# A change to a kernel

A Trainium2 kernel in raw Bass. Each change is traced through the code before it is run; then its result is given, and at the end why.

## The inputs

From the reference program:

~~~python
kernel_name = 'mk_xattn_ffn_d1_seqx_r4_4b1ec3'
~~~

The reference program's inputs, by name, type and shape:

~~~text
x: float32 [4, 512, 512]
ctx_512: float32 [4, 512, 128]
L0_xattn_Wq: float32 [128, 128]
L0_xattn_Wk: float32 [128, 128]
L0_xattn_gamma_raw: float32 []
L0_ffn_gate_w: float32 [8, 512]
L0_ffn_w1: float32 [8, 512, 352]
L0_ffn_w3: float32 [8, 512, 352]
L0_ffn_w2: float32 [8, 352, 512]
L0_ffn_sw1: float32 [512, 704]
L0_ffn_sw3: float32 [512, 704]
L0_ffn_sw2: float32 [704, 512]
~~~

## The kernel

This version passes the check below.

~~~python
from contextlib import ExitStack
import concourse.bass as bass
from concourse import mybir
ALU = mybir.AluOpType
ACT = mybir.ActivationFunctionType
F32 = mybir.dt.float32
BF16 = mybir.dt.bfloat16
I32 = mybir.dt.int32
AX = mybir.AxisListType
P = 128
B, N, DM = 4, 512, 512
DC = 128
HEADS, DH = 4, 32
TOPK_KEEP = int(N * 0.3)
NT = N // P
KC = DM // P
TT = B * NT
E, FI = 8, 352
FS = 2 * FI
SC = -(-FS // P)
FC = -(-FI // P)
SLOTS = 2
PAIRS = TT * P * SLOTS
ET = (PAIRS + E * (P - 1)) // P
HALVINGS = 24
LN_EPS = 1e-5
SIM_SCALE = 1.0 / (float(DH) ** 0.5 * HEADS)
def landed(j, par):
    return 8 * (j + 2 - par)
def chunk_rows(width, c):
    return min(P, width - c * P)
def build(nc, x, ctxt, wq, wk, gamma, gate_w, w1, w3, w2, sw1, sw3, sw2, out, z_dram, res_dram, y_dram):
    with ExitStack() as stack:
        def sb(name, shape, dt=F32):
            return stack.enter_context(nc.sbuf_tensor(name, shape, dt))
        def sem(name):
            return stack.enter_context(nc.semaphore(name))
        w1_sb = sb("w1_sb", [P, E * KC * FI])
        w3_sb = sb("w3_sb", [P, E * KC * FI])
        w2_sb = sb("w2_sb", [P, E * FC * DM])
        sw1_sb = sb("sw1_sb", [P, KC, FS])
        sw3_sb = sb("sw3_sb", [P, KC, FS])
        sw2_sb = sb("sw2_sb", [P, SC, DM])
        w1_v = w1_sb[:].rearrange("p (e k i) -> p e k i", e=E, k=KC)
        w3_v = w3_sb[:].rearrange("p (e k i) -> p e k i", e=E, k=KC)
        w2_v = w2_sb[:].rearrange("p (e c n) -> p e c n", e=E, c=FC)
        def over_w2(at, width):
            return w2_sb[:, at:at + width]
        x1 = [over_w2(i * NT * DM, NT * DM).rearrange("p (t n) -> p t n", t=NT) for i in range(2)]
        hgs = over_w2(2 * NT * DM, SC * N).rearrange("p (c n) -> p c n", c=SC)
        z = over_w2(2 * NT * DM + SC * N, NT * DM).rearrange("p (t n) -> p t n", t=NT)
        zT1 = over_w2(3 * NT * DM + SC * N, KC * N).rearrange("p (k n) -> p k n", k=KC)
        room = sb("room", [P, 8 * 1024])
        def in_room(at, width):
            return room[:, at:at + width]
        S = in_room(0, NT * N).rearrange("p (t n) -> p t n", t=NT)
        A = in_room(NT * N, NT * N).rearrange("p (t n) -> p t n", t=NT)
        zT0 = in_room(2 * NT * N, KC * N).rearrange("p (k n) -> p k n", k=KC)
        c_in = in_room(3 * NT * N, NT * DC).rearrange("p (t d) -> p t d", t=NT)
        cT = in_room(3 * NT * N + N, N)
        qT = in_room(3 * NT * N + 2 * N, N)
        kT = in_room(3 * NT * N + 3 * N, N)
        zT = [zT0, zT1]
        zg = [in_room(i * DM, DM) for i in range(2)]
        zgT = [in_room((2 + i) * DM, DM).rearrange("p (k n) -> p k n", k=KC) for i in range(2)]
        ysb = [in_room((4 + i) * DM, DM) for i in range(2)]
        esil = [in_room(6 * DM + i * FI, FI) for i in range(2)]
        ehg = [in_room(6 * DM + (2 + i) * FI, FI) for i in range(2)]
        hgT = [in_room(6 * DM + 4 * FI + i * FC * P, FC * P).rearrange("p (c n) -> p c n", c=FC) for i in range(2)]
        row0 = w1_sb[:, 0:TT * DM].rearrange("p (t n) -> p t n", t=TT)
        row1 = w3_sb[:, 0:TT * DM].rearrange("p (t n) -> p t n", t=TT)
        res = w2_sb[:, 0:TT * DM].rearrange("p (t n) -> p t n", t=TT)
        ident = sb("ident", [P, P])
        wqk = sw2_sb[:, 0, 0:2 * DC].rearrange("p (a d) -> p a d", a=2)
        wT = sb("wT", [P, 2, DC])
        gw_in = sw2_sb[0:E, 1, :]
        gwT = sb("gwT", [P, KC, E])
        ssil = over_w2(4 * NT * DM + SC * N, N)
        junk = sb("junk", [P, 2, N], mybir.dt.uint8)
        gam = sb("gam", [P, 4])
        pows = sb("pows", [P, HALVINGS + 1])
        wtab = sb("wtab", [P, HALVINGS + 1])
        big = sb("big", [P, 1])
        tD = sb("tD", [P, NT])
        cnt = sb("cnt", [P, NT])
        okc = sb("okc", [P, NT])
        thr = sb("thr", [P, NT])
        st1 = sb("st1", [P, NT, 6])
        mv1 = sb("mv1", [P, NT, 2])
        mv2 = sb("mv2", [P, NT, 2])
        sc1 = sb("sc1", [P, 3, NT])
        sc2 = sb("sc2", [P, 3, NT])
        mhalf = sb("mhalf", [P, NT])
        lg = sb("lg", [P, TT, E])
        ps = stack.enter_context(nc.psum_tensor("ps", [P, 8, 512], F32))
        def bank(i):
            return ps[:, i, :]
        sems = {}
        def sm(name):
            if name not in sems:
                sems[name] = sem(name)
            return sems[name]
        tables = 6 * DM + 4 * FI + 2 * FC * P
        rt = in_room(tables, 6 * TT * E).rearrange("p (a n) -> p a n", a=6)
        iota_e = sb("iota_e", [P, E])
        spare = 4 * NT * DM + SC * N + N
        iota_q = over_w2(spare, P)
        tri = over_w2(spare + P, P)
        ones = over_w2(spare + 2 * P, P)
        iota_j = over_w2(spare + 3 * P, ET)
        tok = sb("tok", [P, TT])
        r16 = sb("r16", [P, 12, TT])
        etab = sb("etab", [P, ET], I32)
        posi = sb("posi", [P, SLOTS, TT], I32)
        tables += 6 * TT * E
        qoh = [in_room(tables + i * P, P) for i in range(2)]
        joh = [in_room(tables + 2 * P + i * ET, ET) for i in range(2)]
        tables += 2 * P + 2 * ET
        e8 = in_room(tables, 6 * E).rearrange("p (a e) -> p a e", a=6)
        tables += 6 * E
        qi, ji = [in_room(tables + i * SLOTS * TT, SLOTS * TT).bitcast(I32).rearrange("p (s t) -> p s t", s=SLOTS) for i in range(2)]
        tokid = sb("tokid", [P, ET], I32)
        gidx = [sb(f"gidx{i}", [P, 1], I32) for i in range(2)]
        consts = sm("consts")
        wload = sm("wload")
        block = stack.enter_context(nc.Block())
        INV_T = 2
        HG0 = 4
        EZ, EH, EHT, EY = 0, 1, 5, 6
        def store_res(sp, b):
            sp.wait_ge(sm("y_added"), NT * (b + 1))
            sp.dma_start(res_dram[b * N:(b + 1) * N].rearrange("(t p) n -> p t n", p=P), x1[b % 2]).then_inc(sm("res_out"), 16)
        @block.sync
        def _(sp):
            sp.dma_start(wqk[:, 0, :], wq[:]).then_inc(sm("wq_in"), 16)
            sp.dma_start(wqk[:, 1, :], wk[:]).then_inc(sm("wq_in"), 16)
            sp.dma_start(gw_in, gate_w[:]).then_inc(sm("wq_in"), 16)
            sp.dma_start(gam[:, 0:1], gamma[:].broadcast_to([P, 1])).then_inc(sm("gamma_in"), 16)
            def load_batch(b):
                if b >= 1:
                    sp.wait_ge(sm("ctx_turned"), b)
                sp.dma_start(c_in, ctxt[b].rearrange("(t p) d -> p t d", p=P)).then_inc(sm(f"ctx_in{b % 2}"), 16)
                if b >= 2:
                    sp.wait_ge(sm("res_out"), 16 * (b - 1))
                sp.dma_start(x1[b % 2], x[b].rearrange("(t p) n -> p t n", p=P)).then_inc(sm(f"x_in{b % 2}"), 16)
            load_batch(0)
            sp.dma_start(sw1_sb[:], sw1.rearrange("(k p) i -> p k i", p=P)).then_inc(sm("sw1_in"), 16)
            sp.dma_start(sw3_sb[:], sw3.rearrange("(k p) i -> p k i", p=P)).then_inc(sm("sw1_in"), 16)
            load_batch(1)
            sp.wait_ge(sm("w_turned"), 1)
            full = FS // P
            sp.dma_start(sw2_sb[:, 0:full, :], sw2[0:full * P].rearrange("(c p) n -> p c n", p=P)).then_inc(sm("sw2_in"), 16)
            sp.dma_start(sw2_sb[0:FS - full * P, full, :], sw2[full * P:FS]).then_inc(sm("sw2_in"), 16)
            for e in range(E):
                sp.dma_start(w1_v[:, e], w1[e].rearrange("(k p) i -> p k i", p=P)).then_inc(wload, 16)
                sp.dma_start(w3_v[:, e], w3[e].rearrange("(k p) i -> p k i", p=P)).then_inc(wload, 16)
            for b in range(B):
                sp.wait_ge(sm("z_done"), NT * (b + 1))
                sp.dma_start(z_dram[b * N:(b + 1) * N].rearrange("(t p) n -> p t n", p=P), z).then_inc(sm("z_out"), 16)
                if b >= 1:
                    store_res(sp, b - 1)
                    if b + 1 < B:
                        load_batch(b + 1)
            store_res(sp, B - 1)
            sp.wait_ge(sm("res_out"), 16 * B)
            sp.wait_ge(sm("z_out"), 16 * B)
            sp.wait_ge(sm("tokid_made"), 1)
            fullf = FI // P
            for e in range(E):
                sp.dma_start(w2_v[:, e, 0:fullf, :], w2[e, 0:fullf * P].rearrange("(c p) n -> p c n", p=P)).then_inc(sm("w2_in"), 16)
                sp.dma_start(w2_v[0:FI - fullf * P, e, fullf, :], w2[e, fullf * P:FI]).then_inc(sm("w2_in"), 16)
            def store_y(j, par):
                sp.wait_ge(sm("y_done"), j + 1)
                sp.dma_start(y_dram[bass.ds(j, 1)].rearrange("a p n -> (a p) n"), ysb[par]).then_inc(sm(f"y_out{par}"), 16)
            for j in range(5):
                store_y(j, j % 2)
            with sp.Fori(5, ET - 1, 2) as j:
                store_y(j, 1)
                store_y(j + 1, 0)
            sp.wait_ge(sm("y_done"), ET)
            sp.wait_ge(sm("res_out"), 16 * B)
            for t in range(TT):
                sp.dma_start(res[:, t, :], res_dram[t * P:(t + 1) * P]).then_inc(sm("res_in"), 16)
            for t in range(TT):
                sp.wait_ge(sm("sum_done"), 2 * t + 2)
                sp.dma_start(out[t * P:(t + 1) * P], res[:, t, :]).then_inc(sm("out_done"), 16)
            sp.wait_ge(sm("out_done"), 16 * TT)
        @block.gpsimd
        def _(gp):
            made = [0]
            def const(ins):
                ins.then_inc(consts, 1)
                made[0] += 1
                gp.wait_ge(consts, made[0])
            const(gp.memset(ones, 1.0))
            const(gp.memset(mhalf[:], -0.5))
            for i in range(HALVINGS + 1):
                const(gp.memset(pows[:, i:i + 1], 2.0 ** -i))
            const(gp.affine_select(out=ident[:], in_=ones, compare_op=ALU.is_equal, fill=0.0, base=0,
                                   pattern=[[-1, P]], channel_multiplier=1))
            gp.sem_inc(sm("ident_made"), 1)
            const(gp.affine_select(out=tri, in_=ones, compare_op=ALU.is_gt, fill=0.0, base=0,
                                   pattern=[[1, P]], channel_multiplier=-1))
            const(gp.iota(iota_q, pattern=[[1, P]], base=0, channel_multiplier=0, allow_small_or_imprecise_dtypes=True))
            const(gp.iota(iota_j, pattern=[[1, ET]], base=0, channel_multiplier=0, allow_small_or_imprecise_dtypes=True))
            const(gp.iota(iota_e[:], pattern=[[1, E]], base=0, channel_multiplier=0, allow_small_or_imprecise_dtypes=True))
            const(gp.iota(tok[:], pattern=[[P, TT]], base=0, channel_multiplier=1, allow_small_or_imprecise_dtypes=True))
            gp.sem_inc(sm("consts_made"), 1)
            step = sm("pool_step")
            steps = [0]
            def link(ins):
                ins.then_inc(step, 1)
                steps[0] += 1
                gp.wait_ge(step, steps[0])
            def blend(b):
                gp.wait_ge(sm("stats1"), NT * (b + 1))
                gp.wait_ge(sm("gamma_made"), 1)
                link(gp.tensor_scalar(sc1[:, 0, :], mv1[:, :, 1], LN_EPS, None, ALU.add))
                link(gp.tensor_tensor(sc1[:, 1, :], sc1[:, 0, :], mhalf[:], ALU.pow))
                link(gp.tensor_scalar(sc1[:, 0, :], sc1[:, 1, :], gam[:, 2:3], None, ALU.mult))
                link(gp.tensor_tensor(sc1[:, 1, :], sc1[:, 0, :], mv1[:, :, 0], ALU.mult))
                link(gp.tensor_scalar(sc1[:, 2, :], sc1[:, 1, :], -1.0, None, ALU.mult))
                link(gp.tensor_scalar(sc1[:, 0, :], sc1[:, 0, :], 1.0, None, ALU.add))
                for t in range(NT):
                    gp.tensor_scalar(x1[b % 2][:, t, :], x1[b % 2][:, t, :], sc1[:, 0, t:t + 1], sc1[:, 2, t:t + 1],
                                     ALU.mult, ALU.add).then_inc(sm("blended"), 1)
            def normed(b):
                gp.wait_ge(sm("stats2"), NT * (b + 1))
                link(gp.tensor_scalar(sc2[:, 0, :], mv2[:, :, 1], LN_EPS, None, ALU.add))
                link(gp.tensor_tensor(sc2[:, 1, :], sc2[:, 0, :], mhalf[:], ALU.pow))
                link(gp.tensor_tensor(sc2[:, 0, :], sc2[:, 1, :], mv2[:, :, 0], ALU.mult))
                link(gp.tensor_scalar(sc2[:, 2, :], sc2[:, 0, :], -1.0, None, ALU.mult))
                if b >= 1:
                    gp.wait_ge(sm("z_out"), 16 * b)
                    gp.wait_ge(sm("z_turned"), KC * b)
                for t in range(NT):
                    gp.tensor_scalar(z[:, t, :], x1[b % 2][:, t, :], sc2[:, 1, t:t + 1], sc2[:, 2, t:t + 1],
                                     ALU.mult, ALU.add).then_inc(sm("z_done"), 1)
            for b in range(B):
                blend(b)
                normed(b)
            gp.wait_ge(sm("z_out"), 16 * B)
            gp.wait_ge(sm("tokid_made"), 1)
            gp.wait_ge(sm("attn_idle"), 1)
            def gather(j, par, first):
                if not first:
                    gp.wait_ge(sm(f"gathered{par}"), landed(j - 2, par))
                    gp.sem_inc(sm("pool_pass"), 1)
                gp.tensor_copy(gidx[par][:], tokid[:, bass.ds(j, 1)]).then_inc(sm("gidx_made"), 1)
                if not first:
                    gp.wait_ge(sm("zg_turned"), j - 1)
                    gp.sem_inc(sm("pool_pass"), 1)
                gp.wait_ge(sm("gidx_made"), j + 1)
                gp.sem_inc(sm("pool_pass"), 1)
                gp.indirect_dma_start(out=zg[par], out_offset=None, in_=z_dram[:],
                                      in_offset=bass.IndirectOffsetOnAxis(ap=gidx[par][:], axis=0)).then_inc(sm(f"gathered{par}"), 16)
            for j in range(3):
                gather(j, j % 2, j < 2)
            with gp.Fori(3, ET - 1, 2) as j:
                gather(j, 1, False)
                gather(j + 1, 0, False)
            for par in range(2):
                gp.wait_ge(sm(f"y_out{par}"), landed(ET - 1 - (ET - 1 - par) % 2, par))
            gp.wait_ge(sm("e_up"), ET)
            for t in range(TT):
                for s, row in ((0, row0), (1, row1)):
                    gp.indirect_dma_start(out=row[:, t, :], out_offset=None, in_=y_dram.rearrange("j p n -> (j p) n"),
                                          in_offset=bass.IndirectOffsetOnAxis(ap=posi[:, s, t:t + 1], axis=0)).then_inc(sm(f"rows_in{t}"), 16)
        ACT_TILES = {True: 2, False: 3}
        def split_tiles(b):
            n = ACT_TILES[b == 0]
            return list(range(NT - n)), list(range(NT - n, NT))
        AT_STEP = [2, 4, 4, 4, 4, 3, 3]
        def halving_range(s):
            return range(sum(AT_STEP[:s]), sum(AT_STEP[:s + 1])) if s < len(AT_STEP) else []
        def counted(b, i):
            before = sum(len(split_tiles(c)[1]) for c in range(b)) * HALVINGS
            return before + (i + 1) * len(split_tiles(b)[1])
        @block.scalar
        def _(act):
            act.wait_ge(sm("gamma_in"), 16)
            act.activation(gam[:, 1:2], gam[:, 0:1], ACT.Tanh, scale=0.5).then_inc(sm("gamma_tanh"), 1)
            act.wait_ge(sm("w_psum"), 1)
            act.copy(wT[:], ps[:, 0, 0:2 * DC].rearrange("p (a d) -> p a d", a=2)).then_inc(sm("w_ev"), 1)
            act.copy(gwT[:], ps[:, 1, 0:KC * E].rearrange("p (k e) -> p k e", e=E)).then_inc(sm("w_ev"), 1)
            def project(b):
                act.wait_ge(sm("ctx_turned"), b + 1)
                if b:
                    act.wait_ge(sm("qk_made"), 2 * b)
                act.copy(cT, bank(0)).then_inc(sm("cT_done"), 1)
                act.wait_ge(sm("qk_made"), 2 * b + 1)
                if b:
                    act.wait_ge(sm("sim_made"), NT * b)
                act.copy(qT, bank(1)).then_inc(sm("qk_done"), 1)
                act.wait_ge(sm("qk_made"), 2 * b + 2)
                act.copy(kT, bank(2)).then_inc(sm("qk_done"), 1)
                for t in range(NT):
                    act.wait_ge(sm("sim_made"), NT * b + t + 1)
                    if b:
                        act.wait_ge(sm("masked"), NT * b)
                    act.activation(S[:, t, :], bank((t + 3) % 4), ACT.Identity, scale=SIM_SCALE).then_inc(sm("sim_done"), 1)
                act.wait_ge(sm("sim_done"), NT * (b + 1))
                if b:
                    act.wait_ge(sm("a_turned"), NT * b)
                for t in range(NT):
                    act.activation(A[:, t, :], S[:, t, :], ACT.Tanh, scale=0.5).then_inc(sm("tanh_done"), 1)
            def count(b, i):
                act.wait_ge(sm("tA_set"), HALVINGS * b + i + 1)
                for t in split_tiles(b)[1]:
                    act.activation(bank(t), S[:, t, :], ACT.Sign, bias=tD[:, t:t + 1], scale=-1.0,
                                   accum_out=cnt[:, t:t + 1]).then_inc(sm("counted"), 1)
            def turn_z(b):
                for k in range(KC):
                    act.wait_ge(sm("z_turned"), KC * b + k + 1)
                    if b >= 2:
                        act.wait_ge(sm("s_up"), SC * (b - 1))
                    act.copy(zT[b % 2][:, k, :], bank(k)).then_inc(sm("zT_done"), 1)
            def silu(b, c):
                m = chunk_rows(FS, c)
                g = SC * b + c
                act.wait_ge(sm("s_up"), g + 1)
                if g >= 1:
                    act.wait_ge(sm("hg_done"), g)
                act.activation(ssil[0:m], bank(HG0 + 2 * (c % 2))[0:m], ACT.Silu).then_inc(sm("silu_done"), 1)
            project(0)
            for i in range(HALVINGS):
                count(0, i)
            turn_z(0)
            for b in range(B):
                if b + 1 < B:
                    project(b + 1)
                for s in range(SC + NT):
                    if s < SC:
                        silu(b, s)
                    if b + 1 < B:
                        for i in halving_range(s):
                            count(b + 1, i)
                    elif s == 0:
                        act.wait_ge(sm("lg_shifted"), 1)
                        act.activation(rt[:, 1, :], rt[:, 0, :], ACT.Exp).then_inc(sm("lg_exp"), 1)
                if b + 1 < B:
                    turn_z(b + 1)
            def silu_e(j, par):
                act.wait_ge(sm("e_up"), j + 1)
                act.activation(esil[par], bank(EH + 2 * par)[:, 0:FI], ACT.Silu).then_inc(sm("e_silu"), 1)
            def zg_ev(j, par):
                act.wait_ge(sm("zg_turned"), j + 1)
                act.copy(zgT[par], bank(EZ).rearrange("p (k n) -> p k n", k=KC)).then_inc(sm("zgT_done"), 1)
            def hgT_ev(j, par):
                act.wait_ge(sm("e_hturned"), j + 1)
                act.copy(hgT[par][:, 0:FC - 1, :], bank(EHT)[:, 0:(FC - 1) * P].rearrange("p (c n) -> p c n", n=P)).then_inc(sm("hgT_done"), 1)
                last = chunk_rows(FI, FC - 1)
                act.copy(hgT[par][0:last, FC - 1, :], bank(EHT)[0:last, (FC - 1) * P:FC * P]).then_inc(sm("hgT_done"), 1)
            def e_step(s, par, lo=True):
                if not isinstance(s, int) or s < ET:
                    if not isinstance(s, int) or s >= 2:
                        act.wait_ge(sm("e_hg"), s - 1)
                    silu_e(s, par)
                if not isinstance(s, int) or s + 1 < ET:
                    if not isinstance(s, int) or s >= 1:
                        act.wait_ge(sm("e_up"), s)
                    zg_ev(s + 1, 1 - par)
                if not isinstance(s, int) or 1 <= s <= ET:
                    if not isinstance(s, int) or s >= 3:
                        act.wait_ge(sm("e_down"), s - 2)
                    hgT_ev(s - 1, 1 - par)
            zg_ev(0, 0)
            for s in range(5):
                e_step(s, s % 2)
            with act.Fori(5, ET - 2, 2) as s:
                e_step(s, 1)
                e_step(s + 1, 0)
            for s in range(ET - 2, ET + 2):
                e_step(s, s % 2)
        @block.vector
        def _(dve):
            step = sm("dve_step")
            steps = [0]
            def link(ins):
                ins.then_inc(step, 1)
                steps[0] += 1
                dve.wait_ge(step, steps[0])
            def follow(ins):
                ins.then_inc(step, 1)
                steps[0] += 1
            def settle():
                dve.wait_ge(step, steps[0])
            dve.wait_ge(sm("gamma_tanh"), 1)
            link(dve.tensor_scalar(gam[:, 2:3], gam[:, 1:2], -0.5, 0.5, ALU.mult, ALU.add))
            dve.tensor_scalar(gam[:, 3:4], gam[:, 1:2], 0.125, 0.125, ALU.mult, ALU.add).then_inc(sm("gamma_made"), 1)
            def stats1(b):
                dve.wait_ge(sm(f"x_in{b % 2}"), 16 * (b // 2 + 1))
                for t in range(NT):
                    link(dve.bn_stats(st1[:, t, :], x1[b % 2][:, t, :]))
                    dve.bn_aggr(mv1[:, t, :], st1[:, t, :]).then_inc(sm("stats1"), 1)
            def open_range(b):
                dve.wait_ge(sm("sim_done"), NT * (b + 1))
                dve.wait_ge(sm("consts_made"), 1)
                link(dve.tensor_reduce(big[:], S, AX.XY, ALU.max, apply_absolute_value=True))
                link(dve.tensor_scalar(big[:].bitcast(I32), big[:].bitcast(I32), 0x7F800000, None, ALU.bitwise_and))
                link(dve.tensor_scalar(wtab[:], pows[:], big[:, 0:1], 2.0, ALU.mult, ALU.mult))
                dve.memset(tD[:], 0.0).then_inc(sm("t_zero"), 1)
                dve.wait_ge(sm("t_zero"), b + 1)
                dve.sem_inc(sm("tA_set"), 1)
            def halve(b, i):
                dt, at = split_tiles(b)
                for t in dt:
                    follow(dve.tensor_scalar(junk[:, t, :], S[:, t, :], tD[:, t:t + 1], None, ALU.is_ge, ALU.add,
                                             accum_out=cnt[:, t:t + 1]))
                settle()
                d = slice(dt[0], dt[-1] + 1)
                a = slice(at[0], at[-1] + 1)
                link(dve.tensor_scalar(okc[:, d], cnt[:, d], float(TOPK_KEEP), -0.5, ALU.is_ge, ALU.add))
                link(dve.scalar_tensor_tensor(tD[:, d], okc[:, d], wtab[:, i:i + 1], tD[:, d], ALU.mult, ALU.add))
                dve.wait_ge(sm("counted"), counted(b, i))
                link(dve.tensor_scalar(okc[:, a], cnt[:, a], float(N - 2 * TOPK_KEEP), -0.5, ALU.is_le, ALU.add))
                ins = dve.scalar_tensor_tensor(tD[:, a], okc[:, a], wtab[:, i:i + 1], tD[:, a], ALU.mult, ALU.add)
                if i + 1 < HALVINGS:
                    ins.then_inc(sm("tA_set"), 1)
                else:
                    link(ins)
            def mask(b):
                link(dve.tensor_scalar(thr[:], tD[:], wtab[:, HALVINGS:HALVINGS + 1], None, ALU.subtract))
                for t in range(NT):
                    link(dve.tensor_scalar(S[:, t, :], S[:, t, :], thr[:, t:t + 1], None, ALU.is_ge))
                    dve.wait_ge(sm("tanh_done"), NT * b + t + 1)
                    dve.scalar_tensor_tensor(A[:, t, :], A[:, t, :], 1.0, S[:, t, :], ALU.add, ALU.mult).then_inc(sm("masked"), 1)
                dve.wait_ge(sm("masked"), NT * (b + 1))
                for t in range(NT):
                    dve.wait_ge(sm("blended"), NT * b + t + 1)
                    follow(dve.scalar_tensor_tensor(x1[b % 2][:, t, :], A[:, t, :], gam[:, 3:4], x1[b % 2][:, t, :], ALU.mult, ALU.add))
                settle()
            def join(b):
                for t in range(NT):
                    dve.wait_ge(sm("a_turned"), NT * b + t + 1)
                    dve.scalar_tensor_tensor(x1[b % 2][:, t, :], bank(t), gam[:, 3:4], x1[b % 2][:, t, :], ALU.mult, ALU.add).then_inc(sm("joined"), 1)
                for t in range(NT):
                    dve.wait_ge(sm("joined"), NT * b + t + 1)
                    link(dve.bn_stats(st1[:, t, :], x1[b % 2][:, t, :]))
                    dve.bn_aggr(mv2[:, t, :], st1[:, t, :]).then_inc(sm("stats2"), 1)
            def logits(b):
                dve.wait_ge(sm("lg_made"), b + 1)
                dve.tensor_copy(lg[:, b * NT:(b + 1) * NT, :], bank(0)[:, 0:NT * E].rearrange("p (t e) -> p t e", e=E)).then_inc(sm("lg_done"), 1)
            def hidden(b, c):
                m = chunk_rows(FS, c)
                dve.wait_ge(sm("silu_done"), SC * b + c + 1)
                if b:
                    dve.wait_ge(sm("s_down"), NT * b)
                dve.tensor_tensor(hgs[0:m, c, :], ssil[0:m], bank(HG0 + 2 * (c % 2) + 1)[0:m], ALU.mult).then_inc(sm("hg_done"), 1)
            def add_y(b, t):
                dve.wait_ge(sm("s_down"), NT * b + t + 1)
                dve.wait_ge(sm("z_done"), NT * (b + 1))
                dve.tensor_tensor(x1[b % 2][:, t, :], bank(HG0 + t), x1[b % 2][:, t, :], ALU.add).then_inc(sm("y_added"), 1)
            def v(i):
                return rt[:, i, :].rearrange("p (t e) -> p t e", e=E)
            def over_e(ap):
                return ap.unsqueeze(2).broadcast_to([P, TT, E])
            def over_t(ap, n=TT):
                return ap.unsqueeze(1).broadcast_to([P, n, E])
            W0, W1, POS0, POS1, Q0, J0 = 0, 1, 2, 3, 4, 6
            def route_a():
                dve.wait_ge(sm("lg_done"), B)
                link(dve.tensor_reduce(r16[:, 8, :], lg[:], AX.X, ALU.max))
                dve.tensor_tensor(v(0), lg[:], over_e(r16[:, 8, :]), ALU.subtract).then_inc(sm("lg_shifted"), 1)
            def first_of(prob, best, oh, tmp):
                link(dve.tensor_tensor(v(tmp), v(prob), over_e(best), ALU.is_equal))
                link(dve.tensor_scalar(v(tmp), v(tmp), -float(E), float(E), ALU.mult, ALU.add))
                link(dve.tensor_tensor(v(tmp), v(tmp), over_t(iota_e[:]), ALU.add))
                link(dve.tensor_reduce(r16[:, 9, :], v(tmp), AX.X, ALU.min))
                link(dve.tensor_tensor(v(oh), over_t(iota_e[:]), over_e(r16[:, 9, :]), ALU.is_equal))
            def route_b():
                dve.wait_ge(sm("lg_exp"), 1)
                link(dve.tensor_reduce(r16[:, 8, :], v(1), AX.X, ALU.add))
                link(dve.reciprocal(r16[:, 9, :], r16[:, 8, :]))
                link(dve.tensor_tensor(v(0), v(1), over_e(r16[:, 9, :]), ALU.mult))
                link(dve.tensor_reduce(r16[:, 10, :], v(0), AX.X, ALU.max))
                first_of(0, r16[:, 10, :], 2, 1)
                link(dve.tensor_scalar(v(1), v(2), -2.0, None, ALU.mult))
                link(dve.tensor_tensor(v(0), v(0), v(1), ALU.add))
                link(dve.tensor_reduce(r16[:, 11, :], v(0), AX.X, ALU.max))
                first_of(0, r16[:, 11, :], 3, 1)
                link(dve.tensor_tensor(r16[:, 8, :], r16[:, 10, :], r16[:, 11, :], ALU.add))
                link(dve.reciprocal(r16[:, 9, :], r16[:, 8, :]))
                link(dve.tensor_tensor(r16[:, W0, :], r16[:, 10, :], r16[:, 9, :], ALU.mult))
                link(dve.tensor_tensor(r16[:, W1, :], r16[:, 11, :], r16[:, 9, :], ALU.mult))
                dve.tensor_tensor(v(0), v(2), v(3), ALU.add).then_inc(sm("chosen"), 1)
            def route_c():
                dve.wait_ge(sm("ranked"), 1)
                T = v(1)
                link(dve.tensor_copy(T, bank(1)[:, 0:TT * E].rearrange("p (t e) -> p t e", e=E)))
                a, b_ = v(4), v(5)
                link(dve.tensor_copy(a, T))
                d = 1
                while d < TT:
                    link(dve.tensor_copy(b_[:, 0:d, :], a[:, 0:d, :]))
                    link(dve.tensor_tensor(b_[:, d:TT, :], a[:, d:TT, :], a[:, 0:TT - d, :], ALU.add))
                    a, b_ = b_, a
                    d *= 2
                link(dve.tensor_copy(e8[:, 0, :], a[:, TT - 1, :]))
                link(dve.tensor_tensor(T, a, T, ALU.subtract))
                lim = b_
                link(dve.tensor_scalar(r16[:, 8, :], iota_j[:, 0:TT], float(P), None, ALU.mult))
                link(dve.tensor_tensor(lim, over_t(e8[:, 0, :]), over_e(r16[:, 8, :]), ALU.is_gt))
                link(dve.tensor_reduce(e8[:, 1, :], lim.rearrange("p t e -> p e t"), AX.X, ALU.add))
                src, dst, d = 1, 2, 1
                while d < E:
                    link(dve.tensor_copy(e8[:, dst, 0:d], e8[:, src, 0:d]))
                    link(dve.tensor_tensor(e8[:, dst, d:E], e8[:, src, d:E], e8[:, src, 0:E - d], ALU.add))
                    src, dst = dst, (3 if dst == 2 else 2)
                    d *= 2
                link(dve.tensor_tensor(e8[:, 4, :], e8[:, src, :], e8[:, 1, :], ALU.subtract))
                link(dve.tensor_scalar(e8[:, 4, :], e8[:, 4, :], float(P), None, ALU.mult))
                link(dve.memset(joh[0], 0.0))
                for e in range(E):
                    link(dve.scalar_tensor_tensor(joh[0], iota_j, e8[:, src, e:e + 1], joh[0], ALU.is_ge, ALU.add))
                link(dve.tensor_scalar(joh[0], joh[0], float(E - 1), None, ALU.min))
                dve.tensor_copy(etab[:], joh[0]).then_inc(sm("etab_made"), 1)
                link(dve.tensor_tensor(T, T, over_t(e8[:, 4, :]), ALU.add))
                link(dve.tensor_tensor(T, T, bank(0)[:, 0:TT * E].rearrange("p (t e) -> p t e", e=E), ALU.add))
                for s in range(SLOTS):
                    link(dve.tensor_tensor(v(4), T, v(2 + s), ALU.mult))
                    link(dve.tensor_reduce(r16[:, POS0 + s, :], v(4), AX.X, ALU.add))
                link(dve.tensor_copy(posi[:], r16[:, POS0:POS0 + SLOTS, :]))
                link(dve.tensor_scalar(qi, posi[:], P - 1, None, ALU.bitwise_and))
                link(dve.tensor_scalar(ji, posi[:], P.bit_length() - 1, None, ALU.logical_shift_right))
                link(dve.tensor_copy(r16[:, Q0:Q0 + SLOTS, :], qi))
                link(dve.tensor_copy(r16[:, J0:J0 + SLOTS, :], ji))
            def invert(c):
                s, t = c // TT, c % TT
                if c >= 2:
                    dve.wait_ge(sm("inv_used"), c - 1)
                else:
                    dve.wait_ge(sm("etab_made"), 1)
                dve.tensor_scalar(qoh[c % 2], iota_q, r16[:, Q0 + s, t:t + 1], None, ALU.is_equal).then_inc(sm("inv_made"), 1)
                dve.tensor_scalar(joh[c % 2], iota_j, r16[:, J0 + s, t:t + 1], tok[:, t:t + 1], ALU.is_equal, ALU.mult).then_inc(sm("inv_made"), 1)
            stats1(0)
            open_range(0)
            for i in range(HALVINGS):
                halve(0, i)
            mask(0)
            join(0)
            logits(0)
            for b in range(B):
                if b + 1 < B:
                    stats1(b + 1)
                    open_range(b + 1)
                for s in range(SC + NT):
                    if s < SC:
                        hidden(b, s)
                    else:
                        add_y(b, s - SC)
                    if b + 1 < B:
                        for i in halving_range(s):
                            halve(b + 1, i)
                        if s == 6:
                            mask(b + 1)
                        if s == 7:
                            join(b + 1)
                    else:
                        if s == 0:
                            route_a()
                        if s == 1:
                            route_b()
                        if s == 4:
                            route_c()
                        if s >= 5:
                            for c in range(SLOTS * TT * (s - 5) // 5, SLOTS * TT * (s - 4) // 5):
                                invert(c)
                if b + 1 < B:
                    logits(b + 1)
            dve.wait_ge(sm("inv_used"), SLOTS * TT)
            dve.tensor_copy(tokid[:], bank(INV_T)[:, 0:ET]).then_inc(sm("tokid_made"), 1)
            def e_step(s, par):
                reg = not isinstance(s, int)
                if reg or s < ET:
                    if reg or s >= 2:
                        dve.wait_ge(sm("e_hturned"), s - 1)
                    dve.wait_ge(sm("e_silu"), s + 1)
                    dve.tensor_tensor(ehg[par], esil[par], bank(EH + 2 * par + 1)[:, 0:FI], ALU.mult).then_inc(sm("e_hg"), 1)
                if reg or s >= 2:
                    if reg or s >= 4:
                        dve.wait_ge(sm(f"y_out{par}"), landed(s - 4, par))
                    dve.wait_ge(sm("e_down"), s - 1)
                    dve.tensor_copy(ysb[par], bank(EY + par)).then_inc(sm("y_done"), 1)
            for s in range(5):
                e_step(s, s % 2)
            with dve.Fori(5, ET - 2, 2) as s:
                e_step(s, 1)
                e_step(s + 1, 0)
            for s in range(ET - 2, ET + 2):
                e_step(s, s % 2)
            for t in range(TT):
                dve.wait_ge(sm("res_in"), 16 * TT)
                dve.wait_ge(sm(f"rows_in{t}"), 16 * SLOTS)
                dve.scalar_tensor_tensor(res[:, t, :], row0[:, t, :], r16[:, W0, t:t + 1], res[:, t, :], ALU.mult, ALU.add).then_inc(sm("sum_done"), 1)
                dve.wait_ge(sm("sum_done"), 2 * t + 1)
                dve.scalar_tensor_tensor(res[:, t, :], row1[:, t, :], r16[:, W1, t:t + 1], res[:, t, :], ALU.mult, ALU.add).then_inc(sm("sum_done"), 1)
        @block.tensor
        def _(pe):
            pe.wait_ge(sm("ident_made"), 1)
            pe.wait_ge(sm("wq_in"), 48)
            for a in range(2):
                pe.transpose(ps[:, 0, a * DC:(a + 1) * DC], wqk[:, a, :], ident[:])
            for k in range(KC):
                ins = pe.transpose(ps[:, 1, k * E:(k + 1) * E], gw_in[:, k * P:(k + 1) * P], ident[0:E, 0:E])
            ins.then_inc(sm("w_psum"), 1)
            pe.wait_ge(sm("w_ev"), 2)
            pe.sem_inc(sm("w_turned"), 1)
            def similar(b):
                if b:
                    pe.wait_ge(sm("lg_done"), b)
                    pe.wait_ge(sm("zT_done"), KC * b)
                pe.wait_ge(sm(f"ctx_in{b % 2}"), 16 * (b // 2 + 1))
                for t in range(NT):
                    ins = pe.transpose(bank(0)[:, t * P:(t + 1) * P], c_in[:, t, :], ident[:])
                ins.then_inc(sm("ctx_turned"), 1)
                pe.wait_ge(sm("cT_done"), b + 1)
                for a in range(2):
                    pe.matmul(bank(1 + a), wT[:, a, :], cT, start=True, stop=True).then_inc(sm("qk_made"), 1)
                pe.wait_ge(sm("qk_done"), 2 * (b + 1))
                for t in range(NT):
                    pe.matmul(bank((t + 3) % 4), qT[:, t * P:(t + 1) * P], kT, start=True, stop=True).then_inc(sm("sim_made"), 1)
            def turn_a(b):
                pe.wait_ge(sm("masked"), NT * (b + 1))
                for t in range(NT):
                    for j in range(NT):
                        ins = pe.transpose(bank(t)[:, j * P:(j + 1) * P], A[:, j, t * P:(t + 1) * P], ident[:])
                    ins.then_inc(sm("a_turned"), 1)
            def turn_z(b):
                pe.wait_ge(sm("z_done"), NT * (b + 1))
                for k in range(KC):
                    for t in range(NT):
                        ins = pe.transpose(bank(k)[:, t * P:(t + 1) * P], z[:, t, k * P:(k + 1) * P], ident[:])
                    ins.then_inc(sm("z_turned"), 1)
                pe.wait_ge(sm("zT_done"), KC * (b + 1))
                for t in range(NT):
                    for k in range(KC):
                        ins = pe.matmul(bank(0)[:, t * E:(t + 1) * E], zT[b % 2][:, k, t * P:(t + 1) * P], gwT[:, k, :],
                                        start=(k == 0), stop=(k == KC - 1))
                ins.then_inc(sm("lg_made"), 1)
            def shared_up(b, c):
                m = chunk_rows(FS, c)
                if c >= 2:
                    pe.wait_ge(sm("hg_done"), SC * b + c - 1)
                elif b:
                    pe.wait_ge(sm("y_added"), NT * b)
                for a, w in ((0, sw1_sb), (1, sw3_sb)):
                    for k in range(KC):
                        ins = pe.matmul(bank(HG0 + 2 * (c % 2) + a)[0:m], w[:, k, c * P:c * P + m], zT[b % 2][:, k, :],
                                        start=(k == 0), stop=(k == KC - 1))
                ins.then_inc(sm("s_up"), 1)
            def shared_down(b, t):
                pe.wait_ge(sm("hg_done"), SC * (b + 1))
                for c in range(SC):
                    m = chunk_rows(FS, c)
                    ins = pe.matmul(bank(HG0 + t), hgs[0:m, c, t * P:(t + 1) * P], sw2_sb[0:m, c, :],
                                    start=(c == 0), stop=(c == SC - 1))
                ins.then_inc(sm("s_down"), 1)
            def invert(c):
                pe.wait_ge(sm("inv_made"), 2 * c + 2)
                pe.matmul(bank(INV_T)[:, 0:ET], qoh[c % 2], joh[c % 2], start=(c == 0), stop=(c == SLOTS * TT - 1)).then_inc(sm("inv_used"), 1)
            similar(0)
            turn_a(0)
            turn_z(0)
            pe.wait_ge(sm("sw1_in"), 32)
            for b in range(B):
                if b + 1 < B:
                    similar(b + 1)
                for s in range(SC + NT):
                    if s < SC:
                        shared_up(b, s)
                    else:
                        if b == 0 and s == SC:
                            pe.wait_ge(sm("sw2_in"), 32)
                        shared_down(b, s - SC)
                    if b + 1 < B:
                        if s == 7:
                            turn_a(b + 1)
                    else:
                        if s == 2:
                            pe.wait_ge(sm("chosen"), 1)
                            pe.matmul(bank(0)[:, 0:TT * E], tri, rt[:, 0, :], start=True, stop=True)
                            pe.matmul(bank(1)[:, 0:TT * E], ones, rt[:, 0, :], start=True, stop=True).then_inc(sm("ranked"), 1)
                        if s >= 6:
                            for c in range(SLOTS * TT * (s - 6) // 5, SLOTS * TT * (s - 5) // 5):
                                invert(c)
                if b + 1 < B:
                    turn_z(b + 1)
            for c in range(SLOTS * TT * 4 // 5, SLOTS * TT):
                invert(c)
            pe.sem_inc(sm("attn_idle"), 1)
            def turn_rows(j, par):
                pe.wait_ge(sm(f"gathered{par}"), landed(j, par))
                for k in range(KC):
                    ins = pe.transpose(bank(EZ)[:, k * P:(k + 1) * P], zg[par][:, k * P:(k + 1) * P], ident[:])
                ins.then_inc(sm("zg_turned"), 1)
            def up(j, par):
                e = pe.value_load(etab[0:1, bass.ds(j, 1)], min_val=0, max_val=E - 1)
                pe.wait_ge(sm("zgT_done"), j + 1)
                for a, w in ((0, w1_v), (1, w3_v)):
                    for k in range(KC):
                        ins = pe.matmul(bank(EH + 2 * par + a)[:, 0:FI], zgT[par][:, k, :],
                                        w[:, bass.ds(e, 1), k, :].rearrange("p a i -> p (a i)"),
                                        start=(k == 0), stop=(k == KC - 1))
                ins.then_inc(sm("e_up"), 1)
            def turn_hidden(j, par):
                pe.wait_ge(sm("e_hg"), j + 1)
                for c in range(FC):
                    m = chunk_rows(FI, c)
                    ins = pe.transpose(bank(EHT)[0:m, c * P:(c + 1) * P], ehg[par][:, c * P:c * P + m], ident[:])
                ins.then_inc(sm("e_hturned"), 1)
            def down(j, par):
                e = pe.value_load(etab[0:1, bass.ds(j, 1)], min_val=0, max_val=E - 1)
                pe.wait_ge(sm("hgT_done"), 2 * j + 2)
                for c in range(FC):
                    m = chunk_rows(FI, c)
                    ins = pe.matmul(bank(EY + par), hgT[par][0:m, c, :],
                                    w2_v[0:m, bass.ds(e, 1), c, :].rearrange("p a n -> p (a n)"),
                                    start=(c == 0), stop=(c == FC - 1))
                ins.then_inc(sm("e_down"), 1)
            def e_step(s, par):
                reg = not isinstance(s, int)
                if reg or s < ET:
                    if reg or s >= 2:
                        pe.wait_ge(sm("e_hg"), s - 1)
                    up(s, par)
                if reg or s + 1 < ET:
                    turn_rows(s + 1, 1 - par)
                if reg or 1 <= s <= ET:
                    if reg or s >= 2:
                        pe.wait_ge(sm("hgT_done"), 2 * (s - 1))
                    turn_hidden(s - 1, 1 - par)
                if reg or s >= 2:
                    if not reg and s == 2:
                        pe.wait_ge(sm("w2_in"), 32 * E)
                    if reg or s >= 4:
                        pe.wait_ge(sm("y_done"), s - 3)
                    down(s - 2, par)
            pe.wait_ge(sm("etab_made"), 1)
            pe.wait_ge(wload, 32 * E)
            turn_rows(0, 0)
            for s in range(5):
                e_step(s, s % 2)
            with pe.Fori(5, ET - 2, 2) as s:
                e_step(s, 1)
                e_step(s + 1, 0)
            for s in range(ET - 2, ET + 2):
                e_step(s, s % 2)
_W = ["L0_ffn_gate_w", "L0_ffn_w1", "L0_ffn_w3", "L0_ffn_w2", "L0_ffn_sw1", "L0_ffn_sw3", "L0_ffn_sw2"]
def kernel(**inputs):
    import numpy as _np
    import concourse.bacc as _bacc
    from concourse.bass_utils import run_bass_kernel_spmd as _run
    nc = _bacc.Bacc("TRN2", target_bir_lowering=False, num_devices=1)
    arrays, args = {}, []
    for name in ["x", "ctx_512", "L0_xattn_Wq", "L0_xattn_Wk", "L0_xattn_gamma_raw"] + _W:
        a = _np.ascontiguousarray(inputs[name])
        if a.ndim == 0:
            a = a.reshape(1, 1)
        arrays[f"in_{name}"] = a
        args.append(nc.dram_tensor(f"in_{name}", a.shape, F32, kind="ExternalInput").ap())
    args.append(nc.dram_tensor("out_0", (TT * P, DM), F32, kind="ExternalOutput").ap())
    args.append(nc.dram_tensor("z_rows", (TT * P, DM), F32, kind="Internal").ap())
    args.append(nc.dram_tensor("res_rows", (TT * P, DM), F32, kind="Internal").ap())
    args.append(nc.dram_tensor("y_rows", (ET, P, DM), F32, kind="Internal").ap())
    build(nc, *args)
    r = _run(nc, [arrays], core_ids=[0])
    return r.results[0]["out_0"].reshape(B, N, DM)
~~~

## The check

Each version is built for the chip and then run in the instruction-level simulator with its race detector on. The run must end, and the outputs must be finite and agree with the reference within bounds. A version can fail by a data race, a semaphore race, a deadlock, NaN or inf, wrong values, a read of memory that it has not written, or a refusal by the build. The simulator fills memory that was never written with NaN and refuses most reads of bytes that still belong to an earlier tile.

## Change 1, to the kernel above

~~~diff
--- before.py
+++ after.py
@@ -7,6 +7,7 @@
 BF16 = mybir.dt.bfloat16
 I32 = mybir.dt.int32
 AX = mybir.AxisListType
+RMAX = bass.bass_isa.ReduceOp.max
 P = 128
 B, N, DM = 4, 512, 512
 DC = 128
@@ -22,7 +23,9 @@
 SLOTS = 2
 PAIRS = TT * P * SLOTS
 ET = (PAIRS + E * (P - 1)) // P
-HALVINGS = 24
+HALVINGS = 12
+BITS = 24
+RANKS = 8
 LN_EPS = 1e-5
 SIM_SCALE = 1.0 / (float(DH) ** 0.5 * HEADS)
 def landed(j, par):
@@ -78,13 +81,17 @@
         ssil = over_w2(4 * NT * DM + SC * N, N)
         junk = sb("junk", [P, 2, N], mybir.dt.uint8)
         gam = sb("gam", [P, 4])
-        pows = sb("pows", [P, HALVINGS + 1])
-        wtab = sb("wtab", [P, HALVINGS + 1])
+        pows = sb("pows", [P, BITS + 1])
+        wtab = sb("wtab", [P, BITS + 1])
         big = sb("big", [P, 1])
         tD = sb("tD", [P, NT])
         cnt = sb("cnt", [P, NT])
         okc = sb("okc", [P, NT])
         thr = sb("thr", [P, NT])
+        top8 = sb("top8", [P, NT, RANKS])
+        oh8 = sb("oh8", [P, NT, RANKS])
+        missed = sb("missed", [P, 2])
+        redo = sb("redo", [1, 1], I32)
         st1 = sb("st1", [P, NT, 6])
         mv1 = sb("mv1", [P, NT, 2])
         mv2 = sb("mv2", [P, NT, 2])
@@ -194,7 +201,7 @@
                 gp.wait_ge(consts, made[0])
             const(gp.memset(ones, 1.0))
             const(gp.memset(mhalf[:], -0.5))
-            for i in range(HALVINGS + 1):
+            for i in range(BITS + 1):
                 const(gp.memset(pows[:, i:i + 1], 2.0 ** -i))
             const(gp.affine_select(out=ident[:], in_=ones, compare_op=ALU.is_equal, fill=0.0, base=0,
                                    pattern=[[-1, P]], channel_multiplier=1))
@@ -236,8 +243,12 @@
                 for t in range(NT):
                     gp.tensor_scalar(z[:, t, :], x1[b % 2][:, t, :], sc2[:, 1, t:t + 1], sc2[:, 2, t:t + 1],
                                      ALU.mult, ALU.add).then_inc(sm("z_done"), 1)
+            def find_missed(b):
+                gp.wait_ge(sm("missed_set"), b + 1)
+                gp.partition_all_reduce(missed[:, 1:2], missed[:, 0:1], P, RMAX).then_inc(sm("missed_any"), 1)
             for b in range(B):
                 blend(b)
+                find_missed(b)
                 normed(b)
             gp.wait_ge(sm("z_out"), 16 * B)
             gp.wait_ge(sm("tokid_made"), 1)
@@ -266,11 +277,11 @@
                 for s, row in ((0, row0), (1, row1)):
                     gp.indirect_dma_start(out=row[:, t, :], out_offset=None, in_=y_dram.rearrange("j p n -> (j p) n"),
                                           in_offset=bass.IndirectOffsetOnAxis(ap=posi[:, s, t:t + 1], axis=0)).then_inc(sm(f"rows_in{t}"), 16)
-        ACT_TILES = {True: 2, False: 3}
+        ACT_TILES = {True: 2, False: 2}
         def split_tiles(b):
             n = ACT_TILES[b == 0]
             return list(range(NT - n)), list(range(NT - n, NT))
-        AT_STEP = [2, 4, 4, 4, 4, 3, 3]
+        AT_STEP = [3, 3, 3, 3]
         def halving_range(s):
             return range(sum(AT_STEP[:s]), sum(AT_STEP[:s + 1])) if s < len(AT_STEP) else []
         def counted(b, i):
@@ -299,10 +310,15 @@
                     if b:
                         act.wait_ge(sm("masked"), NT * b)
                     act.activation(S[:, t, :], bank((t + 3) % 4), ACT.Identity, scale=SIM_SCALE).then_inc(sm("sim_done"), 1)
-                act.wait_ge(sm("sim_done"), NT * (b + 1))
+            def lift(b):
+                act.wait_ge(sm("tA_set"), HALVINGS * b + 1)
                 if b:
                     act.wait_ge(sm("a_turned"), NT * b)
                 for t in range(NT):
+                    act.activation(A[:, t, :], S[:, t, :], ACT.Identity, bias=wtab[:, 0:1]).then_inc(sm("lifted"), 1)
+            def tanh(b):
+                for t in range(NT):
+                    act.wait_ge(sm("top_done"), NT * b + t + 1)
                     act.activation(A[:, t, :], S[:, t, :], ACT.Tanh, scale=0.5).then_inc(sm("tanh_done"), 1)
             def count(b, i):
                 act.wait_ge(sm("tA_set"), HALVINGS * b + i + 1)
@@ -325,6 +341,9 @@
             project(0)
             for i in range(HALVINGS):
                 count(0, i)
+                if i == 0:
+                    lift(0)
+            tanh(0)
             turn_z(0)
             for b in range(B):
                 if b + 1 < B:
@@ -335,6 +354,10 @@
                     if b + 1 < B:
                         for i in halving_range(s):
                             count(b + 1, i)
+                            if i == 0:
+                                lift(b + 1)
+                        if s == 5:
+                            tanh(b + 1)
                     elif s == 0:
                         act.wait_ge(sm("lg_shifted"), 1)
                         act.activation(rt[:, 1, :], rt[:, 0, :], ACT.Exp).then_inc(sm("lg_exp"), 1)
@@ -419,8 +442,49 @@
                     ins.then_inc(sm("tA_set"), 1)
                 else:
                     link(ins)
+            def pick(b):
+                link(dve.tensor_scalar(thr[:], tD[:], wtab[:, HALVINGS:HALVINGS + 1], None, ALU.add))
+                for t in range(NT):
+                    follow(dve.tensor_scalar(bank(t), S[:, t, :], thr[:, t:t + 1], None, ALU.is_lt, ALU.add,
+                                             accum_out=cnt[:, t:t + 1]))
+                settle()
+                for t in range(NT):
+                    dve.wait_ge(sm("lifted"), NT * b + t + 1)
+                    follow(dve.tensor_tensor(A[:, t, :], bank(t), A[:, t, :], ALU.mult))
+                settle()
+                for t in range(NT):
+                    dve.max(top8[:, t, :], A[:, t, :]).then_inc(sm("top_done"), 1)
+                link(dve.tensor_scalar(okc[:], cnt[:], float(TOPK_KEEP - N - 1), None, ALU.add))
+                link(dve.tensor_tensor(oh8[:], iota_e[:].unsqueeze(1).broadcast_to([P, NT, RANKS]),
+                                       okc[:].unsqueeze(2).broadcast_to([P, NT, RANKS]), ALU.is_equal))
+                link(dve.tensor_reduce(missed[:, 0:1], oh8[:], AX.XY, ALU.add))
+                dve.tensor_scalar(missed[:, 0:1], missed[:, 0:1], float(NT), None, ALU.is_lt).then_inc(sm("missed_set"), 1)
+                dve.wait_ge(sm("top_done"), NT * (b + 1))
+                link(dve.tensor_tensor(oh8[:], oh8[:], top8[:], ALU.mult))
+                link(dve.tensor_reduce(thr[:], oh8[:], AX.X, ALU.add))
+                link(dve.tensor_scalar(thr[:], thr[:], wtab[:, 0:1], wtab[:, BITS:BITS + 1], ALU.subtract, ALU.subtract))
+                dve.wait_ge(sm("missed_any"), b + 1)
+                link(dve.tensor_copy(redo[:], missed[0:1, 1:2]))
+                any_missed = dve.value_load(redo[0:1, 0:1], min_val=0, max_val=1)
+                per = NT + 2
+                base = (per * (BITS - HALVINGS) + 1) * b
+                with dve.If(any_missed > 0):
+                    with dve.Fori(HALVINGS, BITS) as i:
+                        for t in range(NT):
+                            dve.tensor_scalar(bank(t), S[:, t, :], tD[:, t:t + 1], None, ALU.is_ge, ALU.add,
+                                              accum_out=cnt[:, t:t + 1]).then_inc(sm("redone"), 1)
+                        dve.wait_ge(sm("redone"), base + NT + (i - HALVINGS) * per)
+                        dve.tensor_scalar(okc[:], cnt[:], float(TOPK_KEEP), -0.5, ALU.is_ge, ALU.add).then_inc(sm("redone"), 1)
+                        dve.wait_ge(sm("redone"), base + NT + 1 + (i - HALVINGS) * per)
+                        dve.scalar_tensor_tensor(tD[:], okc[:], wtab[:, bass.ds(i, 1)], tD[:], ALU.mult, ALU.add).then_inc(sm("redone"), 1)
+                        dve.wait_ge(sm("redone"), base + NT + 2 + (i - HALVINGS) * per)
+                        dve.sem_inc(sm("dve_pass"), 1)
+                    dve.tensor_scalar(thr[:], tD[:], wtab[:, BITS:BITS + 1], None, ALU.subtract).then_inc(sm("redone"), 1)
+                    dve.wait_ge(sm("redone"), base + per * (BITS - HALVINGS) + 1)
+                    dve.sem_inc(sm("dve_pass"), 1)
+                with dve.Else():
+                    dve.sem_inc(sm("redone"), per * (BITS - HALVINGS) + 1)
             def mask(b):
-                link(dve.tensor_scalar(thr[:], tD[:], wtab[:, HALVINGS:HALVINGS + 1], None, ALU.subtract))
                 for t in range(NT):
                     link(dve.tensor_scalar(S[:, t, :], S[:, t, :], thr[:, t:t + 1], None, ALU.is_ge))
                     dve.wait_ge(sm("tanh_done"), NT * b + t + 1)
@@ -537,6 +601,7 @@
             open_range(0)
             for i in range(HALVINGS):
                 halve(0, i)
+            pick(0)
             mask(0)
             join(0)
             logits(0)
@@ -552,7 +617,9 @@
                     if b + 1 < B:
                         for i in halving_range(s):
                             halve(b + 1, i)
-                        if s == 6:
+                        if s == 4:
+                            pick(b + 1)
+                        if s == 5:
                             mask(b + 1)
                         if s == 7:
                             join(b + 1)
@@ -674,7 +741,7 @@
                             pe.wait_ge(sm("sw2_in"), 32)
                         shared_down(b, s - SC)
                     if b + 1 < B:
-                        if s == 7:
+                        if s == 6:
                             turn_a(b + 1)
                     else:
                         if s == 2:
~~~

### Trace

1. Hunks in the diff's order.
 - `RMAX` names a reduce operator. `HALVINGS` becomes 12; `BITS = 24` and `RANKS = 8` are new.
 - `pows` and `wtab` are `BITS + 1` wide. `top8`, `oh8`, `missed` and `redo` are new small SBUF tensors.
 - The pool queue fills 25 `pows` columns. `find_missed(b)` sits between `blend(b)` and `normed(b)`, on `missed_set` and `missed_any`.
 - `ACT_TILES` is 2 for every batch; `AT_STEP` is `[3, 3, 3, 3]`.
 - In ScalarE's `project`, the Tanh over S into A leaves; `lift(b)` writes A early, and `tanh(b)` writes A after `top_done`.
 - `lift` follows count 0. `tanh(0)` precedes `turn_z(0)`; `tanh(b + 1)` comes at s == 5.
 - VectorE gains `pick(b)`: banks 0-3, A, `cnt`, `thr`, an If/Else, and semaphores `top_done`, `missed_set`, `redone`, `dve_pass`.
 - `mask(b)` loses its thr line; it moves to s == 5, `pick` to s == 4, and PE's `turn_a` to s == 6.

2. Counts for the search. `sum(AT_STEP)` is 12, equal to `HALVINGS`, so steps 0 to 3 do three halvings each, and pick at s == 4 comes after the last. `counted(b, i)` is 24b + 2(i + 1): for b = 0, i = 0 it is 2, for i = 11 it is 24, and for b = 1, i = 0 it is 26. ScalarE increments twice per count. `tA_set` rises once in `open_range` and 11 times in `halve`, 12 per batch, matching `HALVINGS * b + i + 1`. These agree.

3. Is the arithmetic of pick right? `wtab[i]` is 2·big·2^-i. After i = 11 the last move is half of `wtab[11]`, so the remaining half width is `wtab[12]`, and `thr = tD + wtab[12]` is the upper end. `cnt` holds the values below it; N - cnt lie at or above. The wanted rank from the top of the remainder, counted from 0, is K - (N - cnt) - 1, which is `cnt + (TOPK_KEEP - N - 1)`. `iota_e` is E = 8 wide, the same as `RANKS`. Lifting by `wtab[0]` makes every S positive, so masked zeros sort last. The final subtraction removes the lift and `wtab[24]`, which covers the rounding of the lift. No fault in values.

4. Does bank use in pick collide? `bank(t)` for t = 0..3 is written by VectorE. ScalarE's Sign outputs go to banks 2 and 3, and `halve` waits `counted` before its last update. ScalarE's S evictions are covered by `sim_done` in `open_range`. PE returns to banks 0-3 in `turn_a`, behind `masked`. The shared FFN uses banks 4 to 7. The multiply has one PSUM input and one SBUF input, which is within the PSUM page's limit of one tensor from PSUM. Ordered.

5. Does A have an order between its writers and readers? `lift(b)` waits `tA_set` at 12b + 1, which VectorE raises after mask(b - 1) has settled its reads of A, and `a_turned` at 4b for PE's reads. Pick waits `lifted` at 4b + t + 1 before it rewrites `A[:, t, :]`, then settles. `dve.max(...)` carries `top_done`, and `tanh` waits `NT * b + t + 1` before overwriting that tile. A is ordered as far as tanh. In mask, `tanh_done` stands before the A multiply. A is closed.

6. Does S have an order between tanh and mask? The reader on ScalarE is `act.activation(A[:, t, :], S[:, t, :], ACT.Tanh, scale=0.5).then_inc(sm("tanh_done"), 1)`. The writer on VectorE is `link(dve.tensor_scalar(S[:, t, :], S[:, t, :], thr[:, t:t + 1], None, ALU.is_ge))`, and only the line after it is `dve.wait_ge(sm("tanh_done"), NT * b + t + 1)`. So for t = 0, S tile 0 is overwritten before the wait for the instruction that reads it.
 In the earlier version Tanh was issued in `project`, ahead of every count on ScalarE's in-order queue; VectorE's `counted` waits then put mask after it. Now tanh comes behind the last count, so `counted` says nothing about it.

7. Could another chain supply that order? For b = 0, VectorE raises `top_done` to 1..4, then does linked small operations, waits `missed_any` at 1, runs `value_load`, takes If or Else, and enters mask. `missed_any` comes from the pool queue, which waited only on `missed_set`, a VectorE increment. Neither passes through ScalarE. ScalarE waits `top_done` 1 and begins Tanh of tile 0. `lifted` was incremented before tanh was issued. In the If branch every wait is on `redone`, VectorE's own. No wait on `tanh_done` or on anything issued after tanh(0) lies before the write of S tile 0.
 For t = 1 the write has `tanh_done` at 1 behind it, but Tanh of tile 1 needs 2; at t = 3 the value waited is 3, while the read finishes at 4. Each tile is one short.

8. A middle batch: for b = 0 in the main loop, s == 5, VectorE runs `hidden(0, 5)`, which waits `silu_done` at 6, then `mask(1)`. ScalarE issues `silu(0, 5)` and afterwards `tanh(1)`. The silu increment precedes tanh, so it orders nothing after it. Batch 3 (loop b = 2) has the same shape. The architecture page of the Trainium skill says the engines run in parallel and are ordered only by semaphores, so this pair stays unordered in every batch.

9. Does the added time hide it? The all-reduce and small operations probably leave ScalarE time to finish tile 0. That is a delay, not an edge; a race detector sees an unordered read and write of the same bytes. Were the write earlier, Tanh would read zeros and ones.

10. Remaining places. `find_missed(b)` waits `missed_set`, which pick raises without needing `normed`; `blend(b)` comes first and serves mask's `blended` wait, so no cycle. `turn_a(b + 1)` at s == 6 waits `masked` from s == 5 on VectorE, and tanh needs only `silu(b, 5)`, whose matmul PE issued at s == 5. `redone` totals 6·12 + 1 = 73 per batch on both branches. `missed[:, 0:1]` is rewritten only after the prior `missed_any`. The Trainium skill does not say how the all-reduce instruction is built.

11. Weighing. Search arithmetic, PSUM and progress hold. The write of S in mask ahead of `tanh_done` is unordered with the moved Tanh read on every batch, first at b = 0, tile 0. The forecast is a data race reported on S; wrong values would be a lesser consequence, and a build refusal of the new operations is a small possibility.

Verdict before the run: it fails with a data race (chance of passing: 5 in 100).

### Result

The version failed with a data race.

~~~text
RaceCondition: Single-core race (core 0)
WRITE(room) without proper synchronization with prior op READ(room) which is Activation instruction #39, but this WRITE is only synchronized with Activation instructions through #38.
Prior Instruction I-649 : ACT Activation wait:S[top_done]>=1 out=[dt.float32@room_set+2048:[[8192, 128], [1, 512]]] in=[dt.float32@room_set:[[8192, 128], [1, 512]], 0, 0.5, 0] func=ActivationFunctionType.Tanh  update:S[tanh_done]++1
Current Instruction I-1328 : DVE TensorScalarPtr out=[dt.float32@room_set:[[8192, 128], [1, 512]]] in=[dt.float32@room_set:[[8192, 128], [1, 512]], dt.float32@thr_set:[[4, 128], [1, 1]]] op0=AluOpType.is_ge reverse0=False op1=AluOpType.bypass reverse1=False apply_transpose=False is_tensor_scalar_addr=False is_scalar_tensor_tensor=False is_tensor_tensor_scan=False negate_second_output=False  update:S[dve_step]++1
~~~

## Trying a fix

Step 6 found this fault. I-649 is the Tanh of S tile 0, Activation instruction #39; I-1328 is the `is_ge` write in `mask`, synchronized only through #38. The `tanh_done` wait must precede that write for every tile t.

~~~diff
--- before.py
+++ after.py
@@ -487,6 +487,6 @@
             def mask(b):
                 for t in range(NT):
+                    dve.wait_ge(sm("tanh_done"), NT * b + t + 1)
                     link(dve.tensor_scalar(S[:, t, :], S[:, t, :], thr[:, t:t + 1], None, ALU.is_ge))
-                    dve.wait_ge(sm("tanh_done"), NT * b + t + 1)
                     dve.scalar_tensor_tensor(A[:, t, :], A[:, t, :], 1.0, S[:, t, :], ALU.add, ALU.mult).then_inc(sm("masked"), 1)
                 dve.wait_ge(sm("masked"), NT * (b + 1))
~~~

The wait for `NT * b + t + 1` now covers both the S write and the A multiply, in every batch. No count changes. Tanh needs only `top_done`, raised in `pick`, and earlier ScalarE work, so the earlier wait closes no cycle. The remaining risk is a second fault in later batches, in the If branch or in the moved `turn_a`, hidden by this early stop; the orders recounted there hold. Chance of passing: 88 in 100.

The patched version passed the check.

The run confirms that `tanh_done` ahead of the `is_ge` write orders the pair in all four batches; the patched version was not run on a chip. This is a cure: the write itself now waits for its tile's read. One wait for `NT * (b + 1)` before the loop would also do, at the cost of overlap across tiles.

## Why change 1 failed

The deciding rule, from the architecture page of the Trainium skill, is that engines run in parallel and are ordered only by semaphores. Before the change the same two `mask` lines were safe because Tanh was issued in `project`, ahead of every `count`, so VectorE's `counted` waits covered it. A chip is exposed too: a late Tanh would read zeros and ones. The failing version was not run on a chip.

The trace in hindsight. The forecast was right. Steps 6 and 7 decided it: the write before the `tanh_done` wait, each tile one increment short, and no other chain through ScalarE. Two small statements are false. Step 7's pool queue "which waited only on `missed_set`" omits `stats1` and `gamma_made` in `blend(0)`; both are VectorE increments, so nothing changes. Step 10's "tanh needs only `silu(b, 5)`" omits its own wait on `top_done`, which `pick` raises at s == 4. These counts hold on recount: 24b + 2(i + 1), 12 `tA_set` per batch, 73 `redone`. The patched version keeps `pick` and `find_missed`, so step 10's finding of no cycle and step 11's doubt about a build refusal are settled for the check.

To carry over. When a read is moved later on its engine's queue, check every in-place write of the bytes it reads: a wait that covered the read by queue order may no longer cover it. Where another engine does the overwrite, some wait or barrier that covers the read, directly or through later compute work on its engine's queue, must then stand ahead of the overwrite, not only ahead of the use of the read's result.
